# A change to a kernel

A Trainium2 kernel in raw Bass. Each change is traced through the code before it is run; then its result is given, and at the end why.

## The inputs

The reference program's inputs, by name, type and shape:

~~~text
x: float32 [3125, 256]
src: int32 [50000]
dst: int32 [50000]
edge_type_20: int32 [50000]
edge_type_8: int32 [50000]
edge_weight1: float32 [50000, 1]
node_type_4: int32 [3125]
L0_gnn_weight: float32 [20, 256, 256]
L1_gnn_W: float32 [256, 256]
L1_gnn_M: float32 [256, 256]
L2_gnn_k_linears: float32 [4, 256, 256]
L2_gnn_q_linears: float32 [4, 256, 256]
L2_gnn_v_linears: float32 [4, 256, 256]
L2_gnn_a_linears: float32 [4, 256, 256]
L2_gnn_relation_att: float32 [8, 4, 64, 64]
L2_gnn_relation_msg: float32 [8, 4, 64, 64]
L2_gnn_relation_pri: float32 [8, 4]
L2_gnn_skip: float32 [4]
L3_gnn_W: float32 [2, 256, 256]
L3_gnn_b: float32 [2, 256]
L3_gnn_resW: float32 [256, 256]
L3_gnn_resb: float32 [256]
~~~

## The kernel

This version passes the check below. Parts that the changes do not touch are left out, as marked.

~~~python
from contextlib import ExitStack
import concourse.bass as bass
from concourse import mybir
F32 = mybir.dt.float32
I32 = mybir.dt.int32
BF16 = mybir.dt.bfloat16
I16 = mybir.dt.int16
U16 = mybir.dt.uint16
ALU = mybir.AluOpType
ACT = mybir.ActivationFunctionType
AX = mybir.AxisListType
P = 128
NODES = 3125
EDGES = 50000
D = 256
HEADS = 4
DK = D // HEADS
RELS20 = 20
RELS8 = 8
NTYPES = 4
SQRT_DK = 8.0
EPS = 1e-5
NT = -(-NODES // P)
LAST = NODES - (NT - 1) * P
ROWS = NT * P
EJ = -(-EDGES // P)
KEYS = NT + 1
PAD_DST = KEYS * P - 1
TILES = 2 * -(-EDGES // (2 * P))
USED = -(-EDGES // P)
PAIRS = TILES // 2
WINDOWS = NT + 1
ITEMS = PAIRS + NT - 1
UNROLL = 4
RING = 16
# ... lines 36 to 41 stand in the diff
ACCW = D + HEADS
GROUPS = NT + NTYPES - 1
REC = 8
F_ROW20, F_SRC, F_ROW8, F_DST, F_WEIGHT = range(5)
NO_DST = 4000.0
# ... lines 47 to 52 left out
def sems(ctx, nc, stage, *names):
    return [ctx.enter_context(nc.semaphore(f"{stage}_{n}")) for n in names]
# ... lines 55 to 59 left out
        m.spent = [made, used]
        block = ctx.enter_context(nc.Block())
        @block.gpsimd
        def _(pool):
            nc.gpsimd.iota(m.iota_i[:, :], [[1, P]], base=0, channel_multiplier=0).then_inc(made, 1)
            nc.gpsimd.iota(m.iota_p[:, :], [[1, 1]], base=0, channel_multiplier=1).then_inc(made, 1)
        @block.vector
        def _(dve):
            dve.wait_ge(made, 2)
            nc.vector.tensor_copy(m.cols[:, :], m.iota_i[:, :]).then_inc(used, 1)
            nc.vector.tensor_copy(m.rowid[:, :], m.iota_p[:, :]).then_inc(used, 1)
            nc.vector.memset(m.ones[:, :], 1.0).then_inc(used, 1)
            nc.vector.memset(m.eps[:, :], EPS).then_inc(used, 1)
            dve.wait_ge(used, 2)
            nc.vector.tensor_scalar(m.ident[:, :], m.cols[:, :], m.rowid[:, :], None, ALU.is_equal)
            nc.vector.tensor_scalar(m.lower[:, :], m.cols[:, :], m.rowid[:, :], None, ALU.is_gt)
class NodeSort:
    def __init__(self, ctx, nc, m, a):
        sb = lambda name, shape, dt=F32: ctx.enter_context(nc.sbuf_tensor(f"kinds_{name}", shape, dt))
        self.nc, self.m, self.a = nc, m, a
        self.types_i = sb("types_i", [P, NT], I32)
# ... lines 81 to 92 left out
        with self.nc.allow_non_contiguous_dma(reason="a node per partition"):
# ... lines 94 to 97 left out
    def zero(self, dve):
# ... lines 99 to 109 left out
    def vector(self, dve, step):
# ... lines 111 to 114 left out
        for k in range(K):
            ins = nc.vector.tensor_scalar(self.hot[:, k, :], self.pos[:, 0, :], float(k), 0.0, ALU.is_equal, ALU.add,
# ... lines 117 to 139 left out
        for t in range(NT):
            ins = nc.vector.tensor_scalar(m.node_mark[:, t, 0:1], m.rowid[:, :], float(t * P), None, ALU.add)
        step(ins)
        first, after, held, base, skew, jump = (self.edge_f[:, k, :] for k in range(6))
# ... lines 144 to 175 left out
def sort_and_relation_table(nc, m, a):
    with ExitStack() as ctx:
        def sb(name, shape, dt=F32):
            return ctx.enter_context(nc.sbuf_tensor(name, shape, dt))
# ... lines 180 to 196 left out
        rec = sb("rec", [P, EJ, REC])
# ... lines 198 to 213 left out
        stored = sems(ctx, nc, "sort", "stored0", "stored1")
# ... lines 215 to 217 left out
        block = ctx.enter_context(nc.Block())
        GROUPS20 = RELS20 * D // 512
        HG = GROUPS20 // 2
        table = m.table20.rearrange("(n r) d -> n (r d)", r=RELS20)
# ... lines 222 to 226 left out
        def _(sp):
            sp.dma_start(dst_i[:, :], a.dst).then_inc(edges_in, 16)
            sp.dma_start(src_i[:, :], a.src).then_inc(inputs, 16)
            sp.dma_start(r20_i[:, :], a.rel20).then_inc(inputs, 16)
            sp.dma_start(r8_i[:, :], a.rel8).then_inc(inputs, 16)
            sp.dma_start(weight[:, :], a.weight).then_inc(inputs, 16)
            nodes.sync(sp)
            sp.wait_ge(x_zero, 1)
            sp.dma_start(m.x[:, 0:NT - 1, :], a.x[0:(NT - 1) * P, :].rearrange("(t p) d -> p t d", p=P)).then_inc(x_in, 16)
            sp.dma_start(m.x[0:LAST, NT - 1, :], a.x[(NT - 1) * P:NODES, :]).then_inc(x_in, 16)
            for r in range(RELS20):
                sp.dma_start(w20[:, :, r * D:(r + 1) * D], a.w20[r].rearrange("(k p) d -> p k d", p=P)).then_inc(w_in, 16)
            def store(t, h):
                sp.dma_start(table[t * P:(t + 1) * P, h * half:(h + 1) * half], tb[:, h, :]).then_inc(stored[h], 16)
            for t in range(NT):
                for h in (0, 1):
                    sp.wait_ge(emptied, t * GROUPS20 + (h + 1) * HG)
                    store(t, h)
            sent = [sum(min(BURST, EJ - g * BURST) for g in range(b, -(-EJ // BURST), 2)) for b in (0, 1)]
            for h in (0, 1):
                sp.wait_ge(stored[h], 16 * NT)
                sp.wait_ge(scattered[h], 16 * sent[h])
        @block.gpsimd
        def _(pool):
            nc.gpsimd.memset(rec[:, :, :], 0.0).then_inc(rec_zero, 1)
            pool.wait_ge(rec_ready, 5)
            for j in range(EJ):
                if j == 0:
                    pool.wait_ge(slots_ready, 1)
                if j == FIRST_COLS:
                    pool.wait_ge(slots_ready, 2)
                b = j // BURST % 2
                if j % BURST == 0 and j >= 2 * BURST:
                    pool.wait_ge(scattered[b], 16 * bursts_before(j)[b])
                pool.indirect_dma_start(
                    out=m.records, out_offset=bass.IndirectOffsetOnAxis(ap=slots[:, j:j + 1], axis=0),
                    in_=rec[:, j, :], in_offset=None).then_inc(scattered[b], 16)
# ... lines 264 to 327 left out
        def _(dve):
            steps = [0]
            def step(ins):
                steps[0] += 1
                ins.then_inc(chain, 1)
                dve.wait_ge(chain, steps[0])
# ... lines 334 to 338 left out
            for h, (lo, hi) in enumerate(HALVES):
                for b in range(KEYS):
                    ins = nc.vector.tensor_scalar(onehot[h][:, b, :], key[:, lo:hi], float(b), 0.0, ALU.is_equal, ALU.add,
# ... lines 342 to 425 left out
            step(nc.vector.tensor_scalar(step_f[:, :], item_f[:, 1, :], float(PAIRS - LAST_PAIRS), 2.0 * RING,
                                         ALU.is_ge, ALU.mult))
            step(nc.vector.memset(m.items[:, :, :], 0))
            step(nc.vector.tensor_tensor(m.items[:, :, I_SLOT], item_n[:, :], step_f[:, :], ALU.add))
            step(nc.vector.tensor_scalar(m.items[:, :, I_NEED], item_f[:, 1, :], 1.0, None, ALU.add))
            step(nc.vector.tensor_copy(m.items[:, :, I_WIN], item_f[:, 0, :]))
# ... lines 432 to 462 stand in the diff
    m.g = ctx.enter_context(nc.sbuf_tensor(f"{stage}_g", [P, 2 * SLOTS, ACCW], F32))
    m.onehot = ctx.enter_context(nc.sbuf_tensor(f"{stage}_onehot", [P, 2 * UNROLL, P], F32))
    next_gather(ctx, nc, m, stage)
def next_gather(ctx, nc, m, stage):
    m.arrived, m.released = sems(ctx, nc, stage, "arrived", "released")
    m.spent += [m.arrived, m.released]
# ... lines 469 to 482 left out
class ItemRegisters:
    SETS = 6
    def __init__(self, eng, m, stage, lo=I_SLOT, hi=I_WIN + 1):
# ... lines 486 to 498 left out
        return self.take(i, I_WIN, 0, NT)
    def free(self):
# ... lines 501 to 508 stand in the diff
            elif ahead_of is not None:
                pool.wait_ge(ahead_of, min(PAIRS - LAST_PAIRS - RING + p + 2, PAIRS))
        for j in range(min(2, USED - 2 * p)):
            t = 2 * p + j
            pool.indirect_dma_start(
                out=m.g[:, 2 * slot_of(p) + j, 0:D], out_offset=None, in_=table,
                in_offset=bass.IndirectOffsetOnAxis(ap=m.rows_i[:, rows, t:t + 1], axis=0)
            ).then_inc(m.gathered[slot_of(p)], 16)
def relay_pairs(sp, m, consumed, ahead, to_the_end=False):
# ... lines 518 to 537 left out
def spread_rows(act, nc, m, dst_bc, i, used, loaded):
# ... lines 539 to 543 left out
    nc.scalar.dma_start(dst_bc[:, k:k + 2, :].rearrange("p i n -> p (i n)"), m.dst_rows[i * 2 * P:(i + 2) * 2 * P]
                        .rearrange("(o n) -> o n", o=1).to_broadcast([P, 4 * P])).then_inc(loaded[k // 2], 16)
class ItemColumns:
    PARTS = [(b, min(P, TILES - b * P)) for b in range(-(-TILES // P))]
    def __init__(self, ctx, nc, m):
# ... lines 549 to 559 stand in the diff
        mm.then_inc(self.turned, 1)
        pe.matmul(bank(m, 6, 0, 2 * ITEMS), m.ones[0:1, :], m.item_tile[:, :, :].rearrange("p i j -> p (i j)"),
                  start=True, stop=True).then_inc(self.placed, 1)
        pe.matmul(bank(m, 7, 0, 2 * ITEMS), m.ones[0:1, :], m.item_low[:, :, :].rearrange("p i j -> p (i j)"),
                  start=True, stop=True).then_inc(self.placed, 1)
        pe.wait_ge(self.copied, 2)
        pe.wait_ge(self.picks, 1)
# ... lines 567 to 570 left out
        mm.then_inc(self.found, 1)
    def scalar(self, act):
        m, nc = self.m, self.nc
        act.wait_ge(self.turned, 1)
        for f in (0, 1):
            whole = self.PARTS[-1][0]
            nc.scalar.activation(self.flat[:, f, 0:whole, :], bank(m, 4 + f, 0, whole * P).rearrange("p (b e) -> p b e", b=whole),
                                 ACT.Copy)
            b, n = self.PARTS[-1]
            nc.scalar.activation(self.flat[0:n, f, b, :], m.ps[0:n, 4 + f, b * P:(b + 1) * P], ACT.Copy).then_inc(self.copied, 1)
        act.wait_ge(self.placed, 2)
        nc.scalar.activation(m.low[:, :], bank(m, 7, 0, 2 * ITEMS), ACT.Copy).then_inc(self.lowered, 1)
        act.wait_ge(self.found, 1)
# ... lines 584 to 589 stand in the diff
        for b, n in self.PARTS:
            ins = nc.vector.tensor_scalar(m.pick[0:n, b, :], m.ps[0:n, 6, 0:2 * ITEMS], float(-b * P), m.rowid[0:n, :],
                                          ALU.add, ALU.is_equal)
        ins.then_inc(self.picks, 1)
        dve.wait_ge(self.found, 1)
        dve.wait_ge(self.lowered, 1)
        nc.vector.tensor_tensor(m.near[:, :], bank(m, 4, 0, 2 * ITEMS), m.low[:, :], ALU.subtract).then_inc(self.ready, 1)
        dve.wait_ge(self.ready, 2)
class TileSort:
    def __init__(self, ctx, nc, m, stage, first, count):
        sb = lambda name, shape: ctx.enter_context(nc.sbuf_tensor(f"{stage}_{name}", shape, F32))
# ... lines 601 to 604 left out
        self.spread, self.ranked, self.permed, self.settled, self.kept = sems(
# ... lines 606 to 651 left out
        sb = lambda name, shape: ctx.enter_context(nc.sbuf_tensor(name, shape, F32))
        self.nc, self.m, self.sorter = nc, m, sorter
        self.flat = sb("flat_sorted", [P, 4, P])
        self.rows = self.flat
        self.turned, self.copied, self.found, self.moved, self.rows_turned, self.rows_copied, self.stored = sems(
            ctx, nc, "sorted_cols", "turned", "copied", "found", "moved", "rows_turned", "rows_copied", "stored")
# ... lines 658 to 708 left out
        self.weights_in, self.product, self.kept = sems(ctx, nc, stage, "self_weights_in", "self_product", "self_kept")
# ... lines 710 to 734 left out
class TurnedTerm:
    EVERY, TURN, MULTIPLY, KEEP = 8, 2, 5, 7
    def __init__(self, ctx, nc, m, stage, weight, bias, source, func):
        sb = lambda name, shape: ctx.enter_context(nc.sbuf_tensor(f"{stage}_{name}", shape, F32))
        self.nc, self.m, self.weight, self.bias, self.source, self.func = nc, m, weight, bias, source, func
        self.w = sb("res_w", [P, 2, D])
        self.xt = sb("res_xt", [P, 2, 2, P])
        self.weights_in, self.turned, self.xt_ready, self.product, self.kept = sems(
            ctx, nc, stage, "res_weights_in", "res_turned", "res_xt_ready", "res_product", "res_kept")
# ... lines 744 to 776 left out
    def vector(self, dve, i, added):
        t = self.tile(i, self.KEEP)
        if t is not None:
            dve.wait_ge(self.product, t + 1)
            self.nc.vector.tensor_tensor(self.m.q[:, t, :], self.bias, bank(self.m, 6 + t % 2, 0, D),
                                         ALU.add).then_inc(self.kept, 1)
def aggregate_edges(nc, m, stage, table, rows, weighted=False, count=False, first=False, sorts=None, own=None, turned=None):
    BANKS = 3
    width = D + 1 if count else D
    with ExitStack() as ctx:
        edge_buffers(ctx, nc, m, stage)
        multiplied, onehot_ready, added, blank = sems(ctx, nc, stage, "multiplied", "onehot_ready", "added", "blank")
        m.spent += [multiplied, onehot_ready, added, blank]
        before = ItemColumns(ctx, nc, m) if first else None
        sorter = TileSort(ctx, nc, m, stage, *sorts) if sorts else None
        self_term = SelfTerm(ctx, nc, m, stage, own) if own is not None else None
        if turned is not None:
            self_term = TurnedTerm(ctx, nc, m, stage, *turned)
        columns = SortedColumns(ctx, nc, m, sorter) if sorts and not first else None
# ... lines 796 to 802 stand in the diff
                self_term.load(sp)
            relay_pairs(sp, m, multiplied, UNROLL)
        @block.scalar
        def _(act):
            if before:
                before.scalar(act)
            if sorter:
                sorter.scalar(act)
            if columns:
                columns.scalar(act)
            if turned is not None:
                self_term.scalar(act)
# ... lines 815 to 848 left out
        def _(dve):
# ... lines 850 to 860 left out
            def onehots(i):
                k = i % UNROLL
                dve.wait_ge(multiplied, i + 1)
                for j in (0, 1):
                    c = 2 * i + j
                    if weighted:
                        ins = nc.vector.tensor_scalar(m.onehot[:, 2 * k + j, :], m.cols[:, :], m.near[:, c:c + 1],
                                                      m.heavy[:, c:c + 1], ALU.is_equal, ALU.mult)
                    else:
                        ins = nc.vector.tensor_scalar(m.onehot[:, 2 * k + j, :], m.cols[:, :], m.near[:, c:c + 1], None,
                                                      ALU.is_equal)
                ins.then_inc(onehot_ready, 1)
            def add(i):
                acc = window(m.acc, regs.win(i), 0, width)
# ... lines 875 to 890 left out
def attention_scores(ctx, nc, m):
    BATCH = 16
    BEST = (7, 4)
    batches = [range(lo, min(lo + BATCH, ITEMS)) for lo in range(0, ITEMS, BATCH)]
    def sb(name, shape, dt=F32):
        return ctx.enter_context(nc.sbuf_tensor(name, shape, dt))
# ... lines 897 to 900 left out
    steps = sb("steps", [P, 2, P + 1])
# ... lines 902 to 929 left out
        relay_pairs(sp, m, multiplied, UNROLL, to_the_end=True)
# ... lines 931 to 984 left out
    def scalar(act):
# ... lines 986 to 989 left out
        for i in range(total):
# ... lines 991 to 1009 left out
            if 0 <= k < ITEMS:
# ... lines 1011 to 1013 left out
                for j in (0, 1):
                    c = 2 * k + j
                    ins = nc.scalar.activation(apart[:, s, j, :], m.cols[:, :], ACT.Abs, bias=m.near_s[:, c:c + 1],
                                               scale=-1.0)
                ins.then_inc(apart_ready, 1)
            k -= 1
            if 0 <= k < ITEMS:
                s = k % UNROLL
                act.wait_ge(apart_ready, k + 1)
                nc.scalar.activation(m.onehot[:, 2 * s:2 * s + 2, :], apart[:, s, :, :], ACT.Relu, bias=m.ones[:, 0:1],
                                     scale=-1.0).then_inc(onehot_ready, 1)
    def vector(dve):
# ... lines 1026 to 1040 left out
        def scores(i):
            rows = m.g[:, bass.ds(regs.slot(i), 2), 0:D]
# ... lines 1043 to 1073 left out
        def candidates(b):
            items = batches[b]
            n = 2 * len(items)
            found = bank(m, BEST[b % 2], 0, n * (HEADS + 1)).rearrange("p (c f) -> p c f", f=HEADS + 1)
# ... lines 1078 to 1118 left out
def attention_sum(ctx, nc, m, scores_released, maxed):
    def sb(name, shape, dt=F32):
        return ctx.enter_context(nc.sbuf_tensor(name, shape, dt))
# ... lines 1122 to 1126 left out
    (spread_ready, onehot_ready, max_spread, diff_ready, exp_ready, by_act, by_dve, multiplied, added) = sems(
        ctx, nc, "sum", "spread_ready", "onehot_ready", "max_spread", "diff_ready", "exp_ready",
        "by_act", "by_dve", "multiplied", "added")
# ... lines 1130 to 1162 left out
    def scalar(act):
# ... lines 1164 to 1168 left out
        for i in range(ITEMS):
# ... lines 1170 to 1179 left out
            for j in (0, 1):
                for h in ACT_HEADS:
                    ins = nc.scalar.activation(vx[:, kk, j, h * DK:(h + 1) * DK],
                                               window(m.g, slot + j, h * DK, (h + 1) * DK), ACT.Copy,
                                               scale=vx[:, kk, j, D + h:D + h + 1])
# ... lines 1185 to 1187 left out
    def vector(dve):
# ... lines 1189 to 1194 left out
        def onehots(i):
# ... lines 1196 to 1201 left out
            for j in (0, 1):
                c = 2 * i + j
                ins = nc.vector.tensor_scalar(m.onehot[:, 2 * (i % UNROLL) + j, :], m.cols[:, :], m.near_s[:, c:c + 1], None,
# ... lines 1205 to 1212 left out
        def weigh(i):
            kk = i % UNROLL
            rows = m.g[:, bass.ds(regs.slot(i), 2), 0:2 * DK]
# ... lines 1216 to 1221 left out
        def add(i):
            acc = window(m.acc, regs.win(i))
# ... lines 1224 to 1238 left out
def attention_edges(nc, m, a):
    with ExitStack() as ctx:
        scores, scores_released, maxed, q_spread = attention_scores(ctx, nc, m)
        sums = attention_sum(ctx, nc, m, scores_released, maxed)
        block = ctx.enter_context(nc.Block())
        @block.sync
        def _(sp):
            scores[0](sp)
            sp.wait_ge(q_spread, ITEMS)
            for ty in range(NTYPES):
                sp.dma_start(m.q[:, 0:2 * NTYPES, :].rearrange("p (k t) d -> p k t d", t=NTYPES)[:, :, ty, :],
                             a.a_lin[ty].rearrange("(k p) d -> p k d", p=P)).then_inc(m.out_weights, 16)
            sums[0](sp)
        @block.gpsimd
        def _(pool):
            scores[1](pool)
            sums[1](pool)
        @block.tensor
        def _(pe):
            scores[2](pe)
            sums[2](pe)
        @block.scalar
        def _(act):
            scores[3](act)
# ... lines 1263 to 1298 stand in the diff
        self.summed, self.stats_ready, self.merged, self.rooted, self.inverted, self.normed = sems(
            ctx, nc, stage, "norm_summed", "norm_stats", "norm_merged", "norm_rooted", "norm_inverted", "normed")
        m.spent += [self.summed, self.stats_ready, self.merged, self.rooted, self.inverted, self.normed]
    def gather_stats(self, dve, t):
        if 0 <= t < NT:
            dve.wait_ge(self.summed, t + 1)
            self.nc.vector.bn_stats(self.m.stats[:, t, :], self.m.acc[:, t, 0:D]).then_inc(self.stats_ready, 1)
    def merge(self, dve, t):
        if 0 <= t < NT:
            dve.wait_ge(self.stats_ready, t + 1)
            self.nc.vector.bn_aggr(self.m.mv[:, t, :], self.m.stats[:, t, :]).then_inc(self.merged, 1)
    def root(self, act, t):
        if 0 <= t < NT:
            act.wait_ge(self.merged, t + 1)
            self.nc.scalar.activation(self.m.std[:, t:t + 1], self.m.mv[:, t, 1:2], ACT.Sqrt, bias=self.m.eps[:, :],
                                      scale=1.0).then_inc(self.rooted, 1)
# ... lines 1315 to 1331 left out
        sb = lambda name, shape: ctx.enter_context(nc.sbuf_tensor(f"{stage}_{name}", shape, F32))
        self.nc, self.m, self.weight, self.table = nc, m, weight, table
# ... lines 1334 to 1336 left out
        self.weights_in, self.turned, self.xt_ready, self.product, self.tb_ready = sems(
            ctx, nc, stage, "weights_in", "turned", "xt_ready", "product", "tb_ready")
        self.stored = sems(ctx, nc, stage, *(f"stored{k}" for k in range(self.SLOTS)))
# ... lines 1340 to 1385 left out
        self.turned, self.xt_ready, self.product, self.joined = sems(ctx, nc, stage, "sum_turned", "sum_xt_ready",
                                                                     "sum_product", "sum_joined")
# ... lines 1388 to 1422 left out
def first_layer_nodes(nc, m, a):
    with ExitStack() as ctx:
        norm = TileNorm(ctx, nc, m, "rel")
        rows = Projection(ctx, nc, m, "conv", a.m1, m.table1, (0, 1, 2), (3, 4, 5))
        marks_back, = sems(ctx, nc, "marks", "marks_back")
        m.spent += [marks_back]
        block = ctx.enter_context(nc.Block())
        @block.gpsimd
        def _(pool):
            for t in range(NT):
                pool.indirect_dma_start(
                    out=m.sorted_marks, out_offset=bass.IndirectOffsetOnAxis(ap=m.node_pos[:, t:t + 1], axis=0),
                    in_=m.node_mark[:, t, :], in_offset=None).then_inc(m.marked, 16)
        @block.sync
        def _(sp):
            rows.load(sp)
            for t in range(NT):
                rows.store(sp, t)
            sp.wait_ge(m.marked, 16 * NT)
            with nc.allow_non_contiguous_dma(reason="two numbers per node"):
                sp.dma_start(m.marks[:, :, :], m.sorted_marks.rearrange("(t p) f -> p t f", p=P)).then_inc(marks_back, 16)
            rows.stored_all(sp)
            sp.wait_ge(marks_back, 16)
        @block.tensor
        def _(pe):
            for i in range(NT + 1):
                rows.turn(pe, i, m.x, norm.normed)
                rows.multiply(pe, i - 1)
        @block.scalar
        def _(act):
            for i in range(NT + 9):
                norm.root(act, i - 3)
                rows.keep_turned(act, i - 6)
                t = i - 7
                if 0 <= t < NT and t % 2:
                    act.wait_ge(norm.normed, t + 1)
                    nc.scalar.activation(m.acc[:, t, :], m.zero[:, :].to_broadcast([P, ACCW]), ACT.Copy)
                rows.to_rows(act, i - 8)
        @block.vector
        def _(dve):
            for i in range(NT + 6):
                t = i - 6
                if 0 <= t < NT and t % 2 == 0:
                    dve.wait_ge(norm.normed, t + 1)
                    nc.vector.memset(m.acc[:, t, :], 0.0)
                norm.vector(dve, i, m.x)
                if i < NT:
                    nc.vector.scalar_tensor_tensor(m.acc[:, i, 0:D], m.acc[:, i, 0:D], 0.0, m.x[:, i, :], ALU.max,
                                                   ALU.add).then_inc(norm.summed, 1)
            nc.vector.memset(m.acc[:, NT, :], 0.0)
def store_rows(sp, m, t, ready, stored):
    sp.wait_ge(ready, t + 1)
# ... lines 1475 to 1486 stand in the diff
        @block.tensor
        def _(pe):
            pe.wait_ge(m.gcn_w_in, 32)
            sums.tensor(pe)
        @block.scalar
        def _(act):
            for i in range(NT + 3):
                sums.keep_turned(act, i)
                t = i - 3
                if 0 <= t < NT:
                    act.wait_ge(sums.joined, t + 1)
                    nc.scalar.activation(m.acc[:, t, 0:D], h[:, t, :], ACT.Relu, scale=m.dis[:, t:t + 1]).then_inc(scaled, 1)
        @block.vector
        def _(dve):
            for t in range(NT):
                sums.join(dve, t, h)
def last_nodes(nc, m, h, out):
    with ExitStack() as ctx:
        norm = TileNorm(ctx, nc, m, "gcn")
        sums = SumProduct(ctx, nc, m, "gcn1", m.gcn_w[:, 1, :, :])
        stored, = sems(ctx, nc, "end", "stored")
        m.spent += [stored]
        block = ctx.enter_context(nc.Block())
        @block.sync
        def _(sp):
            for t in range(NT):
                n = min(P, NODES - t * P)
                sp.wait_ge(norm.normed, t + 1)
                sp.dma_start(out[t * P:t * P + n, :], h[0:n, t, :]).then_inc(stored, 16)
            sp.wait_ge(stored, 16 * NT)
        @block.tensor
        def _(pe):
            sums.tensor(pe)
        @block.scalar
        def _(act):
            for i in range(NT + 4):
                sums.keep_turned(act, i)
                norm.root(act, i - 4)
        @block.vector
        def _(dve):
            for i in range(NT + 7):
                norm.vector(dve, i - 1, h)
                if 1 <= i <= NT:
                    dve.wait_ge(sums.joined, i)
                    nc.vector.scalar_tensor_tensor(m.acc[:, i - 1, 0:D], m.acc[:, i - 1, 0:D], 0.0, m.x[:, i - 1, :], ALU.max,
                                                   ALU.add).then_inc(norm.summed, 1)
# ... lines 1533 to 1538 stand in the diff
        xs = sb("xs5", [P, NT, D])
        xc = sb("xc5", [P, 2, D])
        xt = sb("xt5", [P, 2, 2, P])
# ... lines 1542 to 1558 left out
        placed, stored, q_slots = m.placed, m.stored, m.q_slots
        back = [back0, back1, back2, back3, back4]
# ... lines 1561 to 1563 left out
        block = ctx.enter_context(nc.Block())
        tables = [m.table8k.rearrange("(n r) d -> n (r d)", r=RELS8), m.table8v.rearrange("(n r) d -> n (r d)", r=RELS8)]
        PART = NT // 5
        G = GROUPS
        @block.sync
        def _(sp):
            for j, src in enumerate((a.k_lin, a.v_lin, a.q_lin)):
                for ty in range(NTYPES):
                    sp.dma_start(w[:, :, ty, j * D:(j + 1) * D], src[ty].rearrange("(k p) d -> p k d", p=P)).then_inc(weights_in, 16)
# ... lines 1573 to 1575 left out
                sp.dma_start(rel[o:o + DK, 1, h // 2, :].rearrange("p (r e) -> p r e", r=RELS8),
                             a.rel_msg[:, h, :, :].rearrange("r d e -> d r e")).then_inc(rel_in, 16)
# ... lines 1578 to 1583 stand in the diff
                             .rearrange("(t p) d -> p t d", p=P)).then_inc(back[part], 16)
            for j in (0, 1):
                sp.wait_ge(stored[j], 16 * G)
            for b in (0, 1):
# ... lines 1588 to 1593 stand in the diff
                pool.wait_ge(norm.normed, t + 1)
                pool.indirect_dma_start(
                    out=m.sorted_x, out_offset=bass.IndirectOffsetOnAxis(ap=m.node_pos[:, t:t + 1], axis=0),
                    in_=m.x[:, t, :], in_offset=None).then_inc(placed, 16)
            pool.wait_ge(into_ready, 1)
            for i in range(G):
                where = bass.IndirectOffsetOnAxis(ap=into_i[:, i:i + 1], axis=0)
                pool.wait_ge(q_ready, i + 1)
                pool.indirect_dma_start(out=m.q_rows, out_offset=where, in_=qs[:, i % 2, :],
                                        in_offset=None).then_inc(q_slots[i % 2], 16)
                for j in (0, 1):
                    pool.wait_ge(even, 4 * i + 2 * j + 2)
                    pool.wait_ge(odd, 4 * i + 2 * j + 2)
                    pool.indirect_dma_start(out=tables[j], out_offset=where,
                                            in_=tb[:, j, :, :].rearrange("p r d -> p (r d)"),
                                            in_offset=None).then_inc(stored[j], 16)
# ... lines 1610 to 1734 left out
        def _(dve):
            steps = [0]
            def step(ins):
                steps[0] += 1
                ins.then_inc(chain, 1)
                dve.wait_ge(chain, steps[0])
# ... lines 1741 to 1753 left out
            found = bank(m, 1, 0, 2 * G)
# ... lines 1755 to 1763 left out
            for h in range(HEADS):
# ... lines 1765 to 1767 left out
                ins = nc.vector.tensor_tensor(view(rel[o:o + DK, 0, h // 2, :]), by,
                                              view(m.ps[o:o + DK, 4 + h // 2, 0:512]), ALU.mult)
            ins.then_inc(rel_ready, 1)
            def columns(i):
# ... lines 1772 to 1784 left out
            for i in range(G):
                keep_q(i + 1)
                if i + 2 < G:
                    columns(i + 2)
                to_table(dve, nc.vector.tensor_copy, i, 0, even)
def attention_output(nc, m, a):
# ... lines 1791 to 1818 stand in the diff
        @block.tensor
        def _(pe):
            pe.wait_ge(m.out_weights, 16 * NTYPES)
            def turn(t):
                pe.wait_ge(divided, t + 1)
                if t >= 2:
                    pe.wait_ge(xt_ready, t - 1)
# ... lines 1826 to 1828 left out
            def multiply(t):
                if t >= 2:
                    pe.wait_ge(emptied, t - 1)
                pe.wait_ge(xt_ready, t + 1)
                for k in (0, 1):
                    for n in (0, 1):
                        mm = pe.matmul(bank(m, 2 + 2 * (t % 2) + n, 0, 512), xt[:, t % 2, k, :],
                                       m.q[:, NTYPES * k + 2 * n:NTYPES * k + 2 * n + 2, :].rearrange("p t d -> p (t d)"),
                                       start=(k == 0), stop=(k == 1))
                mm.then_inc(product, 1)
            turn(0)
            for i in range(NT):
                if i + 1 < NT:
                    turn(i + 1)
# ... lines 1843 to 1849 stand in the diff
                    act.wait_ge(turned, i + 1)
                    if i >= 2:
                        act.wait_ge(product, i - 1)
                    nc.scalar.activation(xt[:, i % 2, :, :], bank(m, i % 2, 0, D).rearrange("p (k n) -> p k n", k=2),
                                         ACT.Copy).then_inc(xt_ready, 1)
                norm.root(act, i - 2)
                t = i - 3
                if 0 <= t < NT:
                    act.wait_ge(norm.normed, t + 1)
                    nc.scalar.activation(m.acc[:, t, 0:D], m.x[:, t, :], ACT.Copy, scale=m.dis[:, t:t + 1]).then_inc(scaled, 1)
        @block.vector
        def _(dve):
            steps = [0]
            def step(ins):
# ... lines 1864 to 1870 stand in the diff
                v = m.acc[:, t, 0:D].rearrange("p (h d) -> p h d", d=DK)
                nc.vector.tensor_tensor(v, v, rden[:, t, :].rearrange("p (h o) -> p h o", o=1).to_broadcast([P, HEADS, DK]),
                                        ALU.mult).then_inc(divided, 1)
            def combine(t):
                dve.wait_ge(product, t + 1)
                for ty in range(NTYPES):
                    prev = m.x[:, t, :] if ty == 0 else tmp[:, t % 2, ty - 1, :]
                    into = m.acc[:, t, 0:D] if ty == NTYPES - 1 else tmp[:, t % 2, ty, :]
                    if ty:
                        dve.wait_ge(own, t * 3 + ty)
                    ins = nc.vector.scalar_tensor_tensor(
                        into, bank(m, 2 + 2 * (t % 2) + ty // 2, (ty % 2) * D, (ty % 2 + 1) * D),
                        gates[:, ty, t:t + 1], prev, ALU.mult, ALU.add)
                    if ty < NTYPES - 1:
                        ins.then_inc(own, 1)
                ins.then_inc(norm.summed, 1)
                dve.wait_ge(norm.summed, t + 1)
                dve.sem_inc(emptied, 1)
            for t in range(4):
                divide(t)
            dve.wait_ge(exp_ready, 1)
# ... lines 1892 to 1898 stand in the diff
                    divide(i + 4)
                if i < NT:
                    combine(i)
                    norm.gather_stats(dve, i)
# ... lines 1903 to 1921 stand in the diff
            return ctx.enter_context(nc.sbuf_tensor(name, shape, dt))
        m = Named()
        m.iota_p = sb("iota_p", [P, 1], I32)
# ... lines 1925 to 1927 left out
        m.eps = sb("eps", [P, 1])
# ... lines 1929 to 1937 left out
        m.node_mark = sb("node_mark", [P, NT, 2])
# ... lines 1939 to 1944 left out
        m.ps = ctx.enter_context(nc.psum_tensor("ps", [P, 8, 512], F32))
        m.records = nc.dram_tensor("records", (P * USED, REC), F32, kind="Internal").ap()
        m.table20 = nc.dram_tensor("table20", (ROWS * RELS20, D), F32, kind="Internal").ap()
        m.dst_rows = nc.dram_tensor("dst_rows", (ITEMS * 2 * P,), F32, kind="Internal").ap()
        m.table1 = nc.dram_tensor("table1", (ROWS, D), F32, kind="Internal").ap()
# ... lines 1950 to 1954 left out
        m.sp_tick, = sems(ctx, nc, "own", "sp_tick")
        m.scattered = sems(ctx, nc, "all", "scattered0", "scattered1")
        m.marked, m.placed, m.q_back, m.out_weights = sems(ctx, nc, "all", "marked", "placed", "q_back", "out_weights")
        m.stored = sems(ctx, nc, "all", "stored_k", "stored_v")
        m.q_slots = sems(ctx, nc, "all", "q_slot0", "q_slot1")
# ... lines 1960 to 1966 left out
            def _(pool):
                nc.gpsimd.iota(ids_i[:, :], [[1, ITEMS]], base=0, channel_multiplier=0).then_inc(made, 1)
            @block.vector
            def _(dve):
                dve.wait_ge(made, 1)
                nc.vector.tensor_copy(m.item_ids[:, :], ids_i[:, :])
        sort_and_relation_table(nc, m, a)
        early.close()
        m.rows_i = sb("rows_i", [P, 3, TILES], I32)
        m.near = sb("near", [P, 2 * ITEMS])
        m.acc = sb("acc", [P, WINDOWS, ACCW])
        m.stats = sb("stats", [P, NT, 6])
        m.mv = sb("mv", [P, NT, 2])
        m.std = sb("std", [P, NT])
        m.rstd = sb("rstd", [P, NT])
        m.zero = sb("zero", [P, 1])
        m.dis = sb("dis", [P, NT])
# ... lines 1984 to 1999 stand in the diff
            reload_records(nc, m)
            m.pick = c3.enter_context(nc.sbuf_tensor("pick", [P, 4, 2 * ITEMS], F32))
            m.low = c3.enter_context(nc.sbuf_tensor("low", [P, 2 * ITEMS], F32))
            m.tile_key = c3.enter_context(nc.sbuf_tensor("tile_key", [P, TILES], F32))
            aggregate_edges(nc, m, "rel", m.table20, ROWS20, weighted=True, first=True, sorts=(0, ITEMS))
            with ExitStack() as c4:
# ... lines 2006 to 2037 stand in the diff
        last_nodes(nc, m, h, out)
_INS = {
    "x": "x", "src": "src", "dst": "dst", "rel20": "edge_type_20", "rel8": "edge_type_8", "weight": "edge_weight1",
    "node_type": "node_type_4", "w20": "L0_gnn_weight", "w1": "L1_gnn_W", "m1": "L1_gnn_M",
# ... lines 2042 to 2063 left out
~~~

## The check

Each version is built for the chip and then run in the instruction-level simulator with its race detector on. The run must end, and the outputs must be finite and agree with the reference within bounds. A version can fail by a data race, a semaphore race, a deadlock, NaN or inf, wrong values, a read of memory that it has not written, or a refusal by the build. The simulator fills memory that was never written with NaN and refuses most reads of bytes that still belong to an earlier tile.

## Change 1, to the kernel above

~~~diff
--- before.py
+++ after.py
@@ -36,6 +36,7 @@
 LAST_PAIRS = PAIRS % RING
 SLOTS = RING + LAST_PAIRS
 RELEASE_LAG = 4
+FIRST = 32
 FIRST_COLS = 200
 SPREADS = 8
 assert ITEMS % UNROLL == 0 and USED == EJ
@@ -432,31 +433,32 @@
             step(nc.vector.tensor_copy(m.release[:, :], item_f[:, 2, 0:PAIRS]))
             nodes.vector(dve, step)
 def clear_spent(sp, m):
-    for s in m.spent:
+    clear(sp, take_spent(m))
+def take_spent(m):
+    spent, m.spent = m.spent, []
+    return spent
+def clear(sp, spent):
+    for s in spent:
         sp.sem_clear(s)
-    m.spent = []
 def reload_records(nc, m):
     with ExitStack() as ctx:
-        back, blank = sems(ctx, nc, "sorted", "records_back", "blank")
+        back, blank, m.rest_back = sems(ctx, nc, "sorted", "records_back", "blank", "rest_back")
         block = ctx.enter_context(nc.Block())
+        sorted_records = m.records.rearrange("(p t) f -> p t f", p=P)
         @block.sync
         def _(sp):
-            sp.dma_start(m.rec[:, 0:USED, :], m.records.rearrange("(p t) f -> p t f", p=P)).then_inc(back, 16)
+            sp.dma_start(m.rec[:, 0:FIRST, :], sorted_records[:, 0:FIRST, :]).then_inc(back, 16)
+            sp.dma_start(m.rec[:, FIRST:USED, :], sorted_records[:, FIRST:USED, :]).then_inc(m.rest_back, 16)
             clear_spent(sp, m)
-            m.spent += [back, blank]
+            m.spent += [back, blank, m.rest_back]
         @block.vector
         def _(dve):
-            nc.vector.memset(m.zero[:, :], 0.0)
             nc.vector.memset(m.rec[:, USED:TILES, :], 0.0).then_inc(blank, 1)
             dve.wait_ge(blank, 1)
-            nc.vector.memset(m.rec[:, USED:TILES, F_DST], NO_DST).then_inc(blank, 1)
+            nc.vector.memset(m.rec[:, USED:TILES, F_DST], NO_DST)
+            nc.vector.memset(m.zero[:, :], 0.0)
             dve.wait_ge(back, 16)
-            nc.vector.tensor_copy(m.rows_i[:, ROWS1, :], m.rec[:, :, F_SRC])
-        @block.scalar
-        def _(act):
-            act.wait_ge(blank, 2)
-            act.wait_ge(back, 16)
-            nc.scalar.activation(m.rows_i[:, ROWS20, :], m.rec[:, :, F_ROW20], ACT.Copy)
+            nc.vector.tensor_copy(m.rows_i[:, ROWS20, 0:FIRST], m.rec[:, 0:FIRST, F_ROW20])
 ROWS20, ROWS1, ROWS8 = range(3)
 I_SLOT, I_NEED, I_WIN = range(3)
 def edge_buffers(ctx, nc, m, stage):
@@ -501,8 +503,10 @@
         for held in self.sets:
             for r in held:
                 self.eng.free_register(r)
-def gather_all(pool, m, table, rows, ahead_of=None):
+def gather_all(pool, m, table, rows, ahead_of=None, rest_ready=None):
     for p in range(PAIRS):
+        if rest_ready is not None and 2 * p == FIRST:
+            pool.wait_ge(rest_ready, 1)
         if p % 2 == 0:
             if RING <= p < PAIRS - LAST_PAIRS:
                 pool.wait_ge(m.released, p + 2 - RING)
@@ -549,11 +553,12 @@
         sb = lambda name, shape: ctx.enter_context(nc.sbuf_tensor(name, shape, F32))
         self.nc, self.m = nc, m
         self.flat = sb("flat_records", [P, 2, 4, P])
-        self.turned, self.copied, self.placed, self.picks, self.found, self.lowered, self.ready = sems(
-            ctx, nc, "columns", "turned", "copied", "placed", "picks", "found", "lowered", "ready")
-        m.spent += [self.turned, self.copied, self.placed, self.picks, self.found, self.lowered, self.ready]
+        self.turned, self.copied, self.placed, self.picks, self.found, self.lowered, self.ready, self.rows_ready = sems(
+            ctx, nc, "columns", "turned", "copied", "placed", "picks", "found", "lowered", "ready", "rows_ready")
+        m.spent += [self.turned, self.copied, self.placed, self.picks, self.found, self.lowered, self.ready, self.rows_ready]
     def tensor(self, pe):
         m, nc = self.m, self.nc
+        pe.wait_ge(m.rest_back, 16)
         for f, field in enumerate((F_DST, F_WEIGHT)):
             for b, n in self.PARTS:
                 mm = pe.transpose(m.ps[0:n, 4 + f, b * P:(b + 1) * P], m.rec[:, b * P:b * P + n, field], m.ident[:, :])
@@ -584,6 +589,9 @@
         nc.scalar.activation(m.heavy[:, :], bank(m, 5, 0, 2 * ITEMS), ACT.Copy).then_inc(self.ready, 1)
     def vector(self, dve):
         m, nc = self.m, self.nc
+        dve.wait_ge(m.rest_back, 16)
+        nc.vector.tensor_copy(m.rows_i[:, ROWS20, FIRST:TILES], m.rec[:, FIRST:TILES, F_ROW20]).then_inc(self.rows_ready, 1)
+        nc.vector.tensor_copy(m.rows_i[:, ROWS1, :], m.rec[:, :, F_SRC])
         nc.vector.tensor_scalar(m.tile_key[:, :], m.rec[:, :, F_DST], float(P), m.rowid[:, :], ALU.mult, ALU.add)
         nc.vector.memset(m.dst_s[:, USED:TILES], NO_DST)
         dve.wait_ge(self.placed, 1)
@@ -796,7 +804,7 @@
         block = ctx.enter_context(nc.Block())
         @block.gpsimd
         def _(pool):
-            gather_all(pool, m, table, rows)
+            gather_all(pool, m, table, rows, rest_ready=before.rows_ready if before else None)
         @block.sync
         def _(sp):
             if self_term:
@@ -1263,36 +1271,10 @@
             sums[3](act)
         @block.vector
         def _(dve):
+            for k in (0, 1):
+                nc.vector.tensor_tensor(m.bias[:, k, :], m.bias[:, k, :], m.bias[:, 2, :], ALU.add)
             scores[4](dve)
             sums[4](dve)
-def layer_norm(nc, m, stage, prepare, out):
-    with ExitStack() as ctx:
-        chain, stats_ready, root_ready = sems(ctx, nc, stage, "norm_chain", "norm_stats", "norm_root")
-        m.spent += [chain, stats_ready, root_ready]
-        block = ctx.enter_context(nc.Block())
-        @block.vector
-        def _(dve):
-            steps = [0]
-            def step(ins):
-                steps[0] += 1
-                ins.then_inc(chain, 1)
-                dve.wait_ge(chain, steps[0])
-            prepare(step)
-            for t in range(NT):
-                step_or_none = nc.vector.bn_stats(m.stats[:, t, :], m.acc[:, t, 0:D])
-            step(step_or_none)
-            for t in range(NT):
-                last = nc.vector.bn_aggr(m.mv[:, t, :], m.stats[:, t, :])
-            last.then_inc(stats_ready, 1)
-            dve.wait_ge(root_ready, 1)
-            step(nc.vector.reciprocal(m.rstd[:, :], m.std[:, :]))
-            for t in range(NT):
-                nc.vector.tensor_scalar(out[:, t, 0:D], m.acc[:, t, 0:D], m.mv[:, t, 0:1], m.rstd[:, t:t + 1],
-                                        ALU.subtract, ALU.mult)
-        @block.scalar
-        def _(act):
-            act.wait_ge(stats_ready, 1)
-            nc.scalar.activation(m.std[:, :], m.mv[:, :, 1], ACT.Sqrt, bias=m.eps[:, :], scale=1.0).then_inc(root_ready, 1)
 class TileNorm:
     def __init__(self, ctx, nc, m, stage):
         self.nc, self.m = nc, m
@@ -1475,12 +1457,14 @@
     sp.dma_start(m.table1[t * P:(t + 1) * P, :], m.acc[:, t, 0:D]).then_inc(stored, 16)
 def hidden_nodes(nc, m, a, h):
     with ExitStack() as ctx:
+        old = take_spent(m)
         sums = SumProduct(ctx, nc, m, "gcn0", m.gcn_w[:, 0, :, :])
         scaled, stored = sems(ctx, nc, "gcn0", "scaled", "rows_stored")
         m.spent += [scaled, stored]
         block = ctx.enter_context(nc.Block())
         @block.sync
         def _(sp):
+            clear(sp, old)
             for t in range(NT):
                 store_rows(sp, m, t, scaled, stored)
             sp.wait_ge(stored, 16 * NT)
@@ -1533,6 +1517,7 @@
                 sums.join(dve, i, m.acc)
 def attention_tables(nc, m, a):
     with ExitStack() as ctx:
+        old = take_spent(m)
         def sb(name, shape, dt=F32):
             return ctx.enter_context(nc.sbuf_tensor(name, shape, dt))
         w = sb("w_kvq", [P, 2, NTYPES, 3 * D])
@@ -1578,6 +1563,8 @@
             sp.dma_start(pri[:, :], a.pri.rearrange("(o r) h -> o (r h)", o=1).to_broadcast([P, RELS8 * HEADS])).then_inc(rel_in, 16)
             for k, v in enumerate((a.b[0], a.b[1], a.resb)):
                 sp.dma_start(m.bias[:, k, :], v.rearrange("(o n) -> o n", o=1).to_broadcast([P, D])).then_inc(m.bias_in, 16)
+            sp.dma_start(m.skip[:, :], a.skip.rearrange("(o n) -> o n", o=1).to_broadcast([P, NTYPES])).then_inc(m.skip_in, 16)
+            clear(sp, old)
             sp.wait_ge(placed, 16 * NT)
             for part in range(5):
                 sp.dma_start(xs[:, part * PART:(part + 1) * PART, :], m.sorted_x[part * PART * P:(part + 1) * PART * P, :]
@@ -1588,6 +1575,7 @@
                 sp.wait_ge(q_slots[b], 16 * (G // 2))
             sp.dma_start(m.q[:, 0:NT, :], m.q_rows[0:ROWS, :].rearrange("(t p) d -> p t d", p=P)).then_inc(m.q_back, 16)
             sp.wait_ge(m.bias_in, 48)
+            sp.wait_ge(m.skip_in, 16)
         @block.gpsimd
         def _(pool):
             for t in range(NT):
@@ -1791,28 +1779,24 @@
     with ExitStack() as ctx:
         def sb(name, shape, dt=F32):
             return ctx.enter_context(nc.sbuf_tensor(name, shape, dt))
+        old = take_spent(m)
+        skip = m.skip
         xt = sb("xt8", [P, 2, 2, P])
         rden = sb("rden", [P, NT, HEADS])
-        types_i = sb("types_i8", [P, NT], I32)
-        skip = sb("skip", [P, NTYPES])
         gate = sb("gate", [P, NTYPES])
         gates = sb("gates", [P, NTYPES, NT])
         tmp = sb("tmp8", [P, 2, NTYPES - 1, D])
-        small_in, types_zero, chain, exp_ready, divided, turned, xt_ready, product, emptied, own, scaled, stored = sems(
-            ctx, nc, "out", "small_in", "types_zero", "chain", "exp_ready", "divided", "turned", "xt_ready",
+        chain, exp_ready, divided, turned, xt_ready, product, emptied, own, scaled, stored = sems(
+            ctx, nc, "out", "chain", "exp_ready", "divided", "turned", "xt_ready",
             "product", "emptied", "own", "scaled", "rows_stored")
-        m.spent += [small_in, types_zero, chain, exp_ready, divided, turned, xt_ready, product, emptied, own, scaled, stored]
+        m.spent += [chain, exp_ready, divided, turned, xt_ready, product, emptied, own, scaled, stored]
         norm = TileNorm(ctx, nc, m, "att")
         block = ctx.enter_context(nc.Block())
         @block.sync
         def _(sp):
             for k in (0, 1):
                 sp.dma_start(m.gcn_w[:, k, :, :], a.w3[k].rearrange("(k p) d -> p k d", p=P)).then_inc(m.gcn_w_in, 16)
-            sp.dma_start(skip[:, :], a.skip.rearrange("(o n) -> o n", o=1).to_broadcast([P, NTYPES])).then_inc(small_in, 16)
-            sp.wait_ge(types_zero, 1)
-            with nc.allow_non_contiguous_dma(reason="a node per partition"):
-                sp.dma_start(types_i[:, 0:NT - 1], a.node_type[0:(NT - 1) * P].rearrange("(t p) -> p t", p=P)).then_inc(small_in, 16)
-                sp.dma_start(types_i[0:LAST, NT - 1:NT], a.node_type[(NT - 1) * P:NODES].rearrange("(p o) -> p o", o=1)).then_inc(small_in, 16)
+            clear(sp, old)
             for t in range(NT):
                 store_rows(sp, m, t, scaled, stored)
             sp.wait_ge(stored, 16 * NT)
@@ -1843,7 +1827,6 @@
                 multiply(i)
         @block.scalar
         def _(act):
-            act.wait_ge(small_in, 48)
             nc.scalar.activation(gate[:, :], skip[:, :], ACT.Exp, scale=-1.0).then_inc(exp_ready, 1)
             for i in range(NT + 3):
                 if i < NT:
@@ -1864,7 +1847,6 @@
                 steps[0] += 1
                 ins.then_inc(chain, 1)
                 dve.wait_ge(chain, steps[0])
-            nc.vector.memset(types_i[:, :], 0).then_inc(types_zero, 1)
             step(nc.vector.tensor_scalar(rden[:, :, :], m.acc[:, 0:NT, D:ACCW], 1e-30, None, ALU.max))
             step(nc.vector.reciprocal(rden[:, :, :], rden[:, :, :]))
             def divide(t):
@@ -1892,7 +1874,7 @@
             step(nc.vector.tensor_scalar(gate[:, :], gate[:, :], 1.0, None, ALU.add))
             step(nc.vector.reciprocal(skip[:, :], gate[:, :]))
             for ty in range(NTYPES):
-                ins = nc.vector.tensor_scalar(gates[:, ty, :], types_i[:, :], float(ty), skip[:, ty:ty + 1], ALU.is_equal, ALU.mult)
+                ins = nc.vector.tensor_scalar(gates[:, ty, :], m.node_mark[:, :, 1], float(ty), skip[:, ty:ty + 1], ALU.is_equal, ALU.mult)
             step(ins)
             for i in range(NT + 1):
                 if i + 4 < NT:
@@ -1903,19 +1885,6 @@
                     norm.merge(dve, i)
                 norm.invert(dve, i - 1)
                 norm.norm(dve, i - 1, m.x)
-def vector_block(nc, m, stage, body):
-    with ExitStack() as ctx:
-        chain, = sems(ctx, nc, stage, "chain")
-        m.spent.append(chain)
-        block = ctx.enter_context(nc.Block())
-        @block.vector
-        def _(dve):
-            steps = [0]
-            def step(ins):
-                steps[0] += 1
-                ins.then_inc(chain, 1)
-                dve.wait_ge(chain, steps[0])
-            body(step)
 def four_graph_layers(nc, a, out):
     with ExitStack() as ctx:
         def sb(name, shape, dt=F32):
@@ -1984,16 +1953,15 @@
         m.q = sb("q", [P, WINDOWS, D])
         m.mx = sb("mx", [P, WINDOWS, HEADS])
         m.bias = sb("bias", [P, 3, D])
+        m.skip = sb("skip", [P, NTYPES])
         m.gathered = sems(ctx, nc, "all", *(f"gathered{k}" for k in range(SLOTS)))
         m.gather_stages = 0
-        m.mx_written, m.bias_in, m.gcn_w_in = sems(ctx, nc, "all", "mx_written", "bias_in", "gcn_w_in")
+        m.mx_written, m.bias_in, m.gcn_w_in, m.skip_in = sems(
+            ctx, nc, "all", "mx_written", "bias_in", "gcn_w_in", "skip_in")
         c5 = ctx.enter_context(ExitStack())
         m.near_s = c5.enter_context(nc.sbuf_tensor("near_s", [P, 2 * ITEMS], F32))
         m.near_rep = c5.enter_context(nc.sbuf_tensor("near_rep", [P, 2 * ITEMS * HEADS], F32))
         m.dst_s = c5.enter_context(nc.sbuf_tensor("dst_s", [P, TILES], F32))
-        feat = m.acc[:, 0:NT, 0:D]
-        def relu_add(step):
-            step(nc.vector.scalar_tensor_tensor(feat, feat, 0.0, m.x[:, :, :], ALU.max, ALU.add))
         with ExitStack() as c3:
             m.rec = c3.enter_context(nc.sbuf_tensor("rec_all", [P, TILES, REC], F32))
             m.heavy = c3.enter_context(nc.sbuf_tensor("heavy", [P, 2 * ITEMS], F32))
@@ -2006,32 +1974,13 @@
                 m.xt = c4.enter_context(nc.sbuf_tensor("xt_conv", [P, NT, 2, P], F32))
                 first_layer_nodes(nc, m, a)
                 aggregate_edges(nc, m, "conv_edges", m.table1, ROWS1, count=True, sorts=(ITEMS, USED - ITEMS), own=a.w1)
-        with ExitStack() as c2:
-            block = c2.enter_context(nc.Block())
-            @block.sync
-            def _(sp):
-                clear_spent(sp, m)
         attention_tables(nc, m, a)
         m.scores = c5.enter_context(nc.sbuf_tensor("scores", [P, ITEMS, 2 * HEADS], F32))
         attention_edges(nc, m, a)
-        with ExitStack() as c2:
-            block = c2.enter_context(nc.Block())
-            @block.sync
-            def _(sp):
-                clear_spent(sp, m)
-        def biases(step):
-            for k in (0, 1):
-                step(nc.vector.tensor_tensor(m.bias[:, k, :], m.bias[:, k, :], m.bias[:, 2, :], ALU.add))
-        vector_block(nc, m, "bias", biases)
         c5.close()
         m.gcn_w = sb("gcn_w", [P, 2, 2, D])
         attention_output(nc, m, a)
         aggregate_edges(nc, m, "gcn0_edges", m.table1, ROWS1, turned=(a.resw, m.bias[:, 0, :], m.x, ACT.Copy))
-        with ExitStack() as c2:
-            block = c2.enter_context(nc.Block())
-            @block.sync
-            def _(sp):
-                clear_spent(sp, m)
         h = sb("h", [P, NT, D])
         hidden_nodes(nc, m, a, h)
         aggregate_edges(nc, m, "gcn1_edges", m.table1, ROWS1, turned=(a.resw, m.bias[:, 1, :], h, ACT.Relu))
~~~

### Trace

1. Diff in order.
   - FIRST = 32 is added.
   - `clear_spent` is split into `take_spent` and `clear`.
   - `reload_records` splits its load at column 32, adds semaphore `m.rest_back`, drops its ScalarE part, and fills only `rows_i[:, ROWS20, 0:FIRST]`.
   - `gather_all` gains `rest_ready`.
   - `ItemColumns` gains `rows_ready`, PE and VectorE waits on `rest_back`, and two copies into `rows_i`.
   - `attention_edges` takes over the bias additions.
   - `layer_norm`, `vector_block`, `relu_add` and `feat` go.
   - `hidden_nodes`, `attention_tables` and `attention_output` take the spent list and clear it inside their own blocks.
   - `m.skip` and `m.skip_in` are new. `types_i8`, `small_in` and `types_zero` go, and the gates read `m.node_mark[:, :, 1]`.
   - Three clearing blocks and the bias block are removed.

2. Sizes. PAIRS = ceil(50000/256) = 196, TILES = 392, USED = 391, LAST_PAIRS = 196 % 16 = 4, SLOTS = 20. The first DMA covers columns 0..31, the second 32..390, and the memset column 391. The three sets of bytes are disjoint. The `NO_DST` memset follows `dve.wait_ge(blank, 1)`, so its overlap with the zero memset is ordered.

3. Can the early copy read unloaded records? `dve.wait_ge(back, 16)` precedes the copy of `m.rec[:, 0:FIRST, F_ROW20]`, and `back` now counts only the first DMA. The Trainium skill says that only the full 16 means all data has landed, and one DMA owns this semaphore. The copy reads exactly columns 0..31.

4. Gather trips. p = 0 uses tiles 0 and 1; p = 15 uses 30 and 31, all written by the early copy in the preceding block. At p = 16, `2 * p == FIRST` is 32 == 32, so GpSimd waits for `rows_ready` before tile 32. At p = 195, min(2, 391 - 390) = 1, so only tile 390 is gathered. While GpSimd reads columns 0..31 of ROWS20, VectorE writes 32..391 and the ROWS1 row, which are other bytes. The increment sits on the ROWS20 copy itself, so the wait covers the right write.

5. Can that wait deadlock? `rows_ready` needs `dve.wait_ge(m.rest_back, 16)`, met by a DMA issued in the earlier block. Nothing in that chain needs a gather, provided `before.vector` stands ahead of the edge loop; its call is in lines left out. The ScalarE side prints `before.scalar(act)` first, and `dve.wait_ge(self.ready, 2)` at its end fits a preparation step.

6. Other readers of the late records. PE waits for `rest_back` before its transposes of `m.rec`. VectorE waits before `tile_key` and both copies. ScalarE waits on `turned`, which PE increments after its own wait. `sorter.scalar` comes after `before.scalar`; the bodies of TileSort are left out. Column 391 was set by VectorE in the preceding block, which also orders it for PE. The removed `act.wait_ge(blank, 2)` served only the removed ScalarE copy.

7. `m.rest_back` belongs to the `reload_records` context, yet is used after that context ends. Could another name get the same semaphore while the DMA is in flight? The baseline bears on this: `first_layer_nodes` allocates semaphores after the rel stage's were released and before any clear, and `reload_records` allocates `back` and `blank` before clearing the sort stage's. Released semaphores with nonzero values are therefore not handed straight out again. The list holding `rest_back` is next taken in `attention_tables`, after both its waits were met in the rel block. The allocator itself is not printed, so some risk stays.

8. Moved clears. In `attention_tables`, `old = take_spent(m)` runs before the new semaphores are made, so `old` names only earlier stages' semaphores, whose waits lie in earlier blocks. `attention_output` and `hidden_nodes` have the same order, and `m.spent` becomes a fresh list that takes the new ones. Cross-stage counters `m.bias_in`, `m.skip_in`, `m.gcn_w_in`, `m.out_weights` and `m.gathered` are made under "all" and do not appear in a printed addition to `m.spent`. Does a delayed clear meet a reused number? A new stage would have to receive a semaphore from the stages just finished, which step 7 speaks against. The semaphore count is unchanged: three added (`rest_back`, `rows_ready`, `skip_in`), three gone (`small_in`, `types_zero`, the bias `chain`).

9. Biases. SP waits for `m.bias_in` 48 at the end of `attention_tables`, so rows 0, 1 and 2 have landed before the `attention_edges` block. The two additions write rows 0 and 1 in place and only read row 2, so neither reads the other's output and the lost `step` wait is not needed. The printed readers are the TurnedTerm calls in the two gcn edge stages, in later blocks.

10. `m.skip` is loaded in `attention_tables`, and `sp.wait_ge(m.skip_in, 16)` closes that load there. ScalarE's Exp reads it in `attention_output`, which replaces the `small_in` wait. VectorE overwrites it with the reciprocal only after `dve.wait_ge(exp_ready, 1)` and a stepped addition. It is allocated in the outer context, so `c5.close()` does not release it. It adds 16 bytes per partition; no total can be formed.

11. Is `m.node_mark[:, :, 1]` the node type? Column 0 is written as `m.rowid` plus `t * P`, so the layout is node t*128+p, the same as `types_i` had. The write of column 1 is in lines left out. The pair is scattered by the type-sorted position and read back as "two numbers per node", consistent with type as the second. It is float32, read with step 2, shape [128, 25], matching `gates[:, ty, :]`, and a `[P, 1]` pointer scalar follows: legal on VectorE. A padded row with another value gets gate 0 and affects no output row. The tensor comes from the outer `sb`, so it still lives.

12. Removed helpers. The only printed use of `vector_block` vanishes with it, and no call of `relu_add` or `layer_norm` is printed.

13. Weighing: no certain fault emerges. The riskiest new access is the second half of the record load running into the rel stage; `pe.wait_ge(m.rest_back, 16)`, `dve.wait_ge(m.rest_back, 16)` and the `rows_ready` wait at p = 16 close it. The remaining doubts are semaphore reuse after the early release (C) and the hidden content of `node_mark` column 1 (F). The forecast is a pass.

Verdict before the run: it passes the check (chance of passing: 82 in 100).

### Result

The version passed the check.

## Why change 1 passed

A near version read memory that it had not written, or went out of bounds:

~~~text
RuntimeError: Attempt to read data for sbuf tensor zero (id: 69) accessed memory that's potentially conflicting with
  - count0 (line 180, 
~~~

From that version to this one:

~~~diff
--- before.py
+++ after.py
@@ -457,4 +457,5 @@
             dve.wait_ge(blank, 1)
             nc.vector.memset(m.rec[:, USED:TILES, F_DST], NO_DST)
+            nc.vector.memset(m.zero[:, :], 0.0)
             dve.wait_ge(back, 16)
             nc.vector.tensor_copy(m.rows_i[:, ROWS20, 0:FIRST], m.rec[:, 0:FIRST, F_ROW20])
~~~

The change rewrites the VectorE body of `reload_records`, and `m.zero` is filled there: `nc.vector.memset(m.zero[:, :], 0.0)` moves from the top of the body to just after the `NO_DST` memset. The near version lacks that line, and since it is the only difference, nothing in the near version's `reload_records` writes `m.zero`. Its message says a read of sbuf tensor `zero` touched memory "potentially conflicting" with `count0`, a tensor whose allocating call is in lines left out. Counted in the changed file, line 180 is the `return` of the `sb` helper in `sort_and_relation_table`, so `count0` belongs to that function's stack, which closes before `zero` is allocated. `zero` takes bytes that `count0` had held, and with no write under its own name the read meets the old owner's data.

The read is printed: ScalarE in `first_layer_nodes` runs `nc.scalar.activation(m.acc[:, t, :], m.zero[:, :].to_broadcast([P, ACCW]), ACT.Copy)` for odd tiles, in a later block. The message is cut short, so which read raised it is likely rather than named. The rule is the simulator's, stated under "The check": most reads of bytes that still belong to an earlier tile are refused.

The other moved reads hold too. `pool.wait_ge(rest_ready, 1)` stands before tile 32, and both PE and VectorE wait for `m.rest_back` at 16 before touching the late records.

On a chip. No chip run of this version is shown, and a pass in the simulator leaves that open.

The trace in hindsight. The forecast was right. Steps 3 to 6 close the split load. Step 1's "fills only" is right about `rows_i`, but the body also still fills `m.zero`, merely moved, and no step follows that write, the place where the near version broke.

Step 8's "three added", "three gone" holds: `rest_back`, `rows_ready`, `skip_in` against `small_in`, `types_zero` and the bias `chain`.

Step 7 (reuse of a released semaphore) and step 11 (`node_mark` column 1 as type) rested on code that is not printed; step 5 also leaned on the unseen call of `before.vector`. The pass settles these for the simulator only.

To carry over. When a setup block is rewritten, list every buffer its old body initialised and find each one's write in the new body before its first reader, including small constants read only in later stages.
